# A change to a kernel

A Trainium2 kernel in raw Bass. Each change is traced through the code before it is run; then its result is given, and at the end why.

## The inputs

From the reference program:

~~~python
kernel_name = 'mk_sandwich_d2_jaxref_r8_29ce76'
~~~

The reference program's inputs, by name, type and shape:

~~~text
L0_attn_x: float32 [2, 2048, 128]
L0_attn_Wxproj: float32 [96, 128]
L0_attn_Wdt: float32 [1, 64]
L0_attn_bdt: float32 [1]
L0_attn_Wxs: float32 [16, 128]
L0_attn_A_log: float32 [1, 16]
L0_attn_Wout: float32 [128, 16]
L0_attn_Dp: float32 [128]
L0_ffn_Wg: float32 [8, 128]
L0_ffn_W1: float32 [8, 256, 128]
L0_ffn_W2: float32 [8, 128, 256]
L0_ffn_W3: float32 [8, 256, 128]
L1_attn_gamma: float32 [128]
L1_attn_w_q: float32 [128, 128]
L1_attn_w_kv: float32 [128, 256]
L1_attn_w_out: float32 [128, 128]
L1_ffn_Wg: float32 [8, 128, 512]
L1_ffn_Wu: float32 [8, 128, 512]
L1_ffn_Wd: float32 [8, 512, 128]
L1_ffn_Wr: float32 [128, 8]
~~~

## The kernel

This version passes the check below. Parts that the changes do not touch are left out, as marked.

~~~python
from contextlib import ExitStack
import numpy as np
import concourse.bass as bass
from concourse import mybir
from concourse.bass import ds
F32 = mybir.dt.float32
U32 = mybir.dt.uint32
I32 = mybir.dt.int32
BF16 = mybir.dt.bfloat16
ALU = mybir.AluOpType
ACT = mybir.ActivationFunctionType
AX = mybir.AxisListType
P = 128
NB, L, D = 2, 2048, 128
T = NB * L // P
TB = T // NB
CH = 4
J = TB // CH
W = J * P
NS = 16
E0, CAP, H0 = 8, NB * L // 8, 256
EPS = 1e-5
# ... lines 23 to 38 left out
LEAD = 1
ROWS = D + E0
XG = 12
class Tally:
    def __init__(self, eng, sem):
        self.eng, self.sem, self.base, self.i, self.per, self.k = eng, sem, 0, 0, 0, 0
# ... lines 45 to 50 left out
    def mark(self, ins):
        ins.then_inc(self.sem, 1)
        self.k += 1
        return self.k
    def wait(self, k=None):
        self.eng.wait_ge(self.sem, LEAD + self.i * self.per + (self.base + (self.k if k is None else k)))
def program(nc, inp, outs):
    with ExitStack() as ctx:
        def sb(name, shape, dt=F32):
            return ctx.enter_context(nc.sbuf_tensor(name, shape, dt))
        leading = []
        def sem(name):
            leading.append(ctx.enter_context(nc.semaphore(name)))
            return leading[-1]
        def sw_sem(name):
            return ctx.enter_context(nc.semaphore(name))
        bank = [ctx.enter_context(nc.psum_tensor(f"bank{i}", [P, 512], F32)) for i in range(8)]
# ... lines 68 to 70 left out
        y_dram = nc.dram_tensor("y_dram", [2 * T * P + NT * P + W, D], F32, kind="Internal").ap()
        CON = ("wa", "wxp", "wdt", "bdt", "alog", "wout", "dp", "ident", "wg0")
        LATER = ("blk", "tri", "bits", "low_bit", "quad", "spread", "pcol", "tile128", "emask", "wqkv", "gamma", "wo", "wr", "wo_t",
                 "sums_of", "pairs_of", "one_row", "form_main", "form_rest", "form_pair", "form_one", "mask_head", "tri128", "iota_t", "slot_pad", "choice128", "rev8")
        X = sb("X", [P, NB, CH, W])
        ident = sb("ident", [P, P])
        mhalf = sb("mhalf", [P, 16])
        ones = sb("ones", [P, P])
        arena = sb("arena", [P, 14336])
        def part(at, n, dt=F32):
            v = arena[:, at:at + n]
            return v if dt == F32 else v.bitcast(dt)
# ... lines 83 to 95 stand in the diff
        mv = sb("mv", [P, NB, J, 2])
# ... lines 97 to 111 stand in the diff
        x1T = sb("x1T", [P, NB, W])
        sT = sb("sT", [E0, NB, W])
        wg0 = sb("wg0", [P, E0])
        zero = sb("zero", [P, 4, D])
        blk = sb("blk", [P, P])
        tri = sb("tri", [P, P])
        bits = sb("bits", [P, ROUNDS + 1, 4], U32)
# ... lines 119 to 124 stand in the diff
        onesW = sb("onesW", [P, SEG])
        tile128_b = sb("tile128_b", [P, T], BF16)
        blk_b = sb("blk_b", [P, P], BF16)
        tri_b = sb("tri_b", [P, P], BF16)
# ... lines 129 to 132 left out
        step = sb("step", [P, 1], U32)
# ... lines 134 to 199 left out
        both = part(12032, 128, BF16).rearrange("p (e t) -> p e t", e=E1)
# ... lines 201 to 344 left out
        c_acc = [sw_sem(f"c_added_{k}") for k in range(4)]
        s_pch = sem("pool_chain")
        s_w1 = sem("ffn1_weights")
# ... lines 348 to 354 stand in the diff
        s_dvech = sem("dve_chain")
        s_actch = sem("act_chain")
        s_wdt = sem("wdt_product")
        s_wa = sem("wa_ready")
        s_ea = sem("exp_alog")
        a_var = sem("a_var")
        a_rstd = sem("a_rstd")
        a_xnmr = sem("a_shift")
        a_xn = sem("a_xn")
# ... lines 364 to 369 stand in the diff
        a_hc = sem("a_hc")
        a_y = sem("a_y")
        a_yvar = sem("a_y_var")
        a_yrstd = sem("a_y_rstd")
        a_ynmr = sem("a_y_shift")
        a_yn = sem("a_yn")
        a_x1var = sem("a_x1_var")
        a_x1rstd = sem("a_x1_rstd")
        a_x1n = sem("a_x1n")
        a_x1t_ps = sem("a_x1t_in_psum")
        a_x1t = sem("a_x1t")
        a_st_ps = sem("a_score_rows_in_psum")
        a_st = sem("a_score_rows")
# ... lines 383 to 391 stand in the diff
        def early(g, n):
            return isinstance(g.n, int) and g.n < n
        class Tile:
            def __init__(self, i, k):
                self.n, self.lap, self.ring, self.pair = 4 * i + k, i + k // 4, k % 4, k % 2
        def straight(count, step, lead, lag):
            for s in range(-lead, count + lag):
                step(lambda d: Tile(0, s + d) if 0 <= s + d < count else None)
        def pipeline(eng, count, step, lead, lag, chain=None, per=0):
            def alone(s):
                if chain:
                    chain.begin(0, 0)
                step(lambda d: Tile(0, s + d) if 0 <= s + d < count else None)
# ... lines 405 to 425 left out
        def groups(eng, step, lead, lag, first, chain=None, per=0):
# ... lines 427 to 447 left out
        SCORES = 16 * 2 * NB
# ... lines 449 to 454 left out
        Xv = X[:, :, :, :].rearrange("p b c (j d) -> p c b j d", j=J)
        @block.sync
        def _(sp):
# ... lines 458 to 462 left out
            for c in range(CH):
                for b in range(NB):
                    sp.dma_start(Xv[:, c, b], x_d[c, :, b]).then_inc(s_x[c], 16)
            for name in LATER:
                sp.dma_start(tiles[name][:], inp[name]).then_inc(s_later, 16)
            for c in range(CH):
                for b in range(NB):
                    sp.wait_ge(a_x1n, LEAD + c * 2 + b + 1)
                    sp.dma_start(row_d[c, b, :, :, 0:D], row[:, b]).then_inc(a_rowst, 16)
                for b in range(NB):
                    sp.wait_ge(a_st, LEAD + c * 2 + b + 1)
                    for h in range(2):
                        q = 2 * (CH * b + c) + h
                        sp.dma_start(srch[q:P:16, :], sT[:, b, h * SEG:(h + 1) * SEG]).then_inc(a_scst, 16)
            sp.wait_ge(a_rowst, LEAD + 32 * CH)
            sp.wait_ge(a_scst, LEAD + SCORES * CH)
# ... lines 479 to 483 left out
            for k in range(4):
                sp.wait_ge(c_acc[k], 16 * E0)
# ... lines 486 to 496 left out
            def store_rows(at):
                g = at(0)
                if g:
                    sp.wait_ge(q_row, LEAD + g.n + 1)
                    sp.dma_start(row3_d[ds(g.place, 1)].rearrange("o p j d -> (o p) j d"),
                                 row[:, g.b]).then_inc(q_rowst[g.b], 16)
            groups(sp, store_rows, 0, 0, 0)
            sp.wait_ge(f_weights, LEAD + 2)
            for u in range(2):
                sp.wait_ge(q_rowst[u], LEAD + 16 * CH)
# ... lines 507 to 521 left out
            sp.wait_ge(s_out, LEAD + 16 * NB * CH)
        @block.gpsimd
        def _(pool):
            nc.gpsimd.memset(mhalf[:], -0.5)
            nc.gpsimd.memset(ones[:], 1.0)
            nc.gpsimd.memset(carry[:], 0.0).then_inc(s_fill, 1)
            pool.wait_ge(s_fill, LEAD + 1)
            nc.gpsimd.memset(onesW[:], 1.0)
            nc.gpsimd.memset(zero[:], 0.0).then_inc(s_fill, 1)
# ... lines 531 to 547 stand in the diff
            pc = Tally(pool, s_pch)
            def pool_gate(n):
                pc.wait()
                pc.mark(nc.gpsimd.tensor_tensor(pgate[:, n:n + 1], ones[:, 0:1], ones[:, 0:1], ALU.add))
# ... lines 552 to 555 left out
            def gather0(e):
                pool.wait_ge(c_lst, LEAD + e + 1)
                for k in range(4):
# ... lines 559 to 561 left out
                    nc.gpsimd.indirect_dma_start(xg[:, n % XG], None, x1row_dram,
                                                 bass.IndirectOffsetOnAxis(ap=idx[:, e, k:k + 1].bitcast(U32), axis=0)
                                                 ).then_inc(c_xg[n % 8], 16)
            def add0(e):
# ... lines 566 to 568 left out
                for k in range(4):
                    n = 4 * e + k
                    pool.wait_ge(c_yw, LEAD + n + 1)
                    nc.gpsimd.indirect_dma_start(sum_dram, bass.IndirectOffsetOnAxis(ap=idx[:, e, k:k + 1].bitcast(U32),
                                                                                     axis=0),
# ... lines 574 to 580 left out
            def power(out, u, wait, n, done):
                pool.wait_ge(wait, LEAD + n)
                nc.gpsimd.tensor_tensor(out, ve[:, u], mhalf[:, 0:J], ALU.pow).then_inc(done, 1)
# ... lines 584 to 590 left out
            def key_pass(at):
# ... lines 592 to 598 left out
                if g:
                    power(rstd[:, g.b], g.b, d_xvar, g.n + 1, d_xrstd)
                    pool.wait_ge(d_xrstd, LEAD + g.n + 1)
                    nc.gpsimd.tensor_tensor(std_x2[:, g.b], ve[:, g.b], rstd[:, g.b], ALU.mult).then_inc(d_std, 1)
# ... lines 603 to 614 left out
            for u in range(2):
                pool.wait_ge(q_rowst[u], LEAD + 16 * CH)
            pool.wait_ge(f_wst, LEAD + 16)
            def route(at):
# ... lines 619 to 627 left out
                if o:
# ... lines 629 to 631 left out
                    nc.gpsimd.indirect_dma_start(y_dram, bass.IndirectOffsetOnAxis(ap=sidx1[:, o.n:o.n + 1].bitcast(U32),
                                                                                   axis=0),
                                                 yr[:, o.ring], None).then_inc(f_st[o.ring], 16)
            straight(NT, route, 3, 3)
            def last_factor(at):
# ... lines 637 to 640 left out
                at_least(pool, g_out, g.n - 1)
                pc.mark(nc.gpsimd.tensor_tensor(nmr[:, g.b], mv[:, g.b, :, 0], rstd[:, g.b], ALU.mult))
                pc.wait()
                nc.gpsimd.tensor_tensor(nmr[:, g.b], shift2[:, g.place], nmr[:, g.b], ALU.subtract).then_inc(g_nmr, 1)
            each_group(last_factor, 0)
        @block.scalar
        def _(act):
            ch = Tally(act, s_actch)
            tiles = dict(wa=wa, wxp=wxp, wdt=wdt, bdt=bdt, alog=negA, wout=wout, dp=dp, ident=ident, wg0=wg0)
            for name in CON:
                act.dma_start(tiles[name][:], inp[name]).then_inc(s_const, 16)
            for each in leading[2 * opening // 3:opening]:
                act.sem_inc(each, LEAD)
            act.wait_ge(s_alog, LEAD + 1)
# ... lines 655 to 706 stand in the diff
            act.wait_ge(c_mxps, LEAD + 2)
            nc.scalar.activation(base[:, 2:3], bank[4][:, 0:1], ACT.Copy, scale=-1.0).then_inc(c_ex, 1)
            act.wait_ge(c_ex, LEAD + 1)
            nc.scalar.activation(ex[:], srch[:], ACT.Exp, bias=base[:, 2:3]).then_inc(c_ex, 1)
            def places(e):
                act.wait_ge(c_hotb, LEAD + e + 1)
                at_least(act, c_lps, e - 1)
                nc.scalar.activation(oneB[:, e % 2, :, 0:16], hotB[:, e % 2], ACT.Copy, scale=pcol[:, 0:1]).then_inc(c_valp, 1)
# ... lines 715 to 717 left out
            nc.scalar.activation(wo_wr[:], bank[0][:, E1:2 * E1], ACT.Copy).then_inc(r_wr, 1)
            def move0(at):
                n, m, o = at(1), at(0), at(-1)
                if n:
# ... lines 722 to 724 left out
                    nc.scalar.activation(xgT[:, n.pair], bank[0][:, 0:P], ACT.Copy).then_inc(c_xt, 1)
# ... lines 726 to 728 left out
                if o:
# ... lines 730 to 732 left out
                    nc.scalar.activation(gT[:, o.pair], bank[4 + o.pair][:, 0:H0], ACT.Copy).then_inc(c_gt, 1)
# ... lines 734 to 743 left out
            def key_pass(at):
                g, m = at(1), at(0)
                def evict(j):
                    if m:
# ... lines 748 to 752 left out
                        nc.scalar.activation(kx[:, j, :, P + 1 + HALF:], qkv[:, NV:NKV].rearrange("p (h n) -> p h n", h=HD),
                                             ACT.Copy).then_inc(d_kv, 1)
                        nc.scalar.activation(vx[:, j, :, 1:], qkv[:, 0:NV].rearrange("p (h e) -> p h e", h=HD),
                                             ACT.Copy).then_inc(d_kv, 1)
# ... lines 757 to 759 left out
                if m:
                    act.wait_ge(d_qt, LEAD + m.n + 1)
                    nc.scalar.activation(qT[:, ds(m.place, 1)].rearrange("p o w -> p (o w)"), bank[7][:],
                                         ACT.Copy).then_inc(q_t, 1)
                evict(3)
                if g:
# ... lines 766 to 768 left out
                    normalise(lambda j: xn[:, g.b, j], tokens(g), g.b).then_inc(d_xn, 1)
# ... lines 770 to 772 left out
                    nc.scalar.activation(xnT[:, g.b], bank[0][:], ACT.Copy).then_inc(d_xt, 1)
            groups(act, key_pass, 1, 0, 2)
            def query_pass(at):
# ... lines 776 to 779 left out
                if m:
                    act.wait_ge(q_otps, LEAD + m.n + 1)
                    nc.scalar.activation(oT[:], bank[6][:], ACT.Copy).then_inc(q_ot, 1)
# ... lines 783 to 785 left out
                if l:
                    act.wait_ge(q_out, LEAD + 2 * l.n + 1)
                    nc.scalar.activation(outT[:, 0], bank[3][:], ACT.Copy).then_inc(q_num, 1)
                if n:
# ... lines 790 to 792 left out
                    nc.scalar.activation(pairs[:], bank[RISE[0]][:], ACT.Square, bias=one_row[:, 0:1]).then_inc(q_sq, 1)
            each_group(query_pass, 2)
            for q in range(len(QUARTERS)):
                act.wait_ge(r_one_hots, LEAD + 2 * q + 1)
                nc.scalar.activation(one_hi[:, q, 1].rearrange("p n t -> p (n t)"), one_hi[:, q, 0].rearrange("p n t -> p (n t)"),
                                     ACT.Copy, scale=pcol1[:, 0:1]).then_inc(r_places, 1)
                if q == 0:
                    act.wait_ge(r_choices, LEAD + 2)
                    nc.scalar.activation(top[:, 1], top[:, 1], ACT.Exp).then_inc(f_weights, 1)
            act.wait_ge(s_w1, LEAD + 32)
            act.wait_ge(r_lists, LEAD + 1)
            def move(at):
                k, m = at(2), at(0)
                if k:
# ... lines 807 to 809 left out
                    nc.scalar.activation(xrT[:, k.ring], bank[(0, 7)[k.pair]][:, 0:D], ACT.Copy).then_inc(f_xt, 1)
# ... lines 811 to 813 left out
                if k:
# ... lines 815 to 817 left out
                    nc.scalar.activation(wnow[:, k.pair], wgu[:, ds(e, 1)].rearrange("p o n -> p (o n)"),
                                         ACT.Copy).then_inc(f_w, 1)
            pipeline(act, NT, move, 2, 0)
            x_l = X[:].rearrange("p b c (j d) -> p (b c) j d", j=J)
            def finish(at):
# ... lines 823 to 825 left out
                for j in range(J):
                    last = nc.scalar.activation(x_l[:, g.place, j], x_l[:, g.place, j], ACT.Identity,
                                                bias=nmr[:, g.b, j:j + 1])
# ... lines 829 to 831 left out
        def _(dve):
            ch = Tally(dve, s_dvech)
            def stats(src, b, mean_var, out, ready):
                nc.vector.memset(gate[:], 0.0)
                for j in range(J):
                    last = nc.vector.bn_stats(st[:, b, j], src(j))
                ch.mark(last)
# ... lines 839 to 854 stand in the diff
            nc.vector.tensor_scalar(negA[:], negA[:], 85.0, None, ALU.min).then_inc(s_alog, 1)
            nc.vector.tensor_scalar(diagD[:], ident[:], dp[:, 0:1], None, ALU.mult)
            dve.wait_ge(s_ea, LEAD + 1)
            nc.vector.tensor_scalar(negA[:], negA[:], -1.0, None, ALU.mult)
# ... lines 859 to 919 stand in the diff
            def count(thr, out, junk):
                return nc.vector.tensor_scalar(junk[:], srch[:], thr.bitcast(F32), None, ALU.is_ge, ALU.add, accum_out=out)
            ch.begin(0, 0)
# ... lines 923 to 925 left out
            ch.mark(nc.vector.memset(step[:], 0))
            ch.wait()
            dve.wait_ge(a_scst, LEAD + SCORES * CH)
            count(step[:], cntb[:, 0:1], hit).then_inc(c_cnt, 1)
            nc.vector.tensor_reduce(cg[:, 3:4], srch[:], AX.X, ALU.max).then_inc(c_mx, 1)
            dve.wait_ge(c_tot, LEAD + 1)
            ch.mark(nc.vector.tensor_scalar(step[:].bitcast(I32), total[:, 0:1], float(CAP), -1.0, ALU.is_lt, ALU.mult))
            ch.wait()
            ch.mark(nc.vector.tensor_tensor(cand[:, 0], bits[:, 0], step[:].to_broadcast([P, 4]), ALU.bitwise_xor))
            ch.wait()
            def spread_max():
# ... lines 937 to 940 left out
                nc.vector.tensor_copy(mrow[:, 1].rearrange("p (e s) -> p e s", e=E0),
                                      mrow[:, 0, 0:E0].unsqueeze(2).to_broadcast([1, E0, 16])).then_inc(c_mx, 1)
# ... lines 943 to 959 left out
            count(cand[:, 1, 1:2], cntb[:, 0:1], hit).then_inc(c_cnt, 1)
# ... lines 961 to 1059 left out
            def stats1(src, u, ready):
# ... lines 1061 to 1071 left out
                if ready is not None:
                    last.then_inc(ready, 1)
# ... lines 1074 to 1076 left out
            def shift(u, wait, n, done):
                dve.wait_ge(wait, LEAD + n)
                nc.vector.scalar_tensor_tensor(nmr[:, u], mv[:, u, :, 0], -1.0, rstd[:, u], ALU.mult,
                                               ALU.mult).then_inc(done, 1)
# ... lines 1081 to 1093 left out
            def key_pass(at):
# ... lines 1095 to 1114 left out
                if g:
# ... lines 1116 to 1118 left out
                    for j in range(J):
                        xc = xl[:, ds(g.place, 1), j].rearrange("p o d -> p (o d)")
# ... lines 1121 to 1147 left out
            def do(ins):
                ch.mark(ins)
                ch.wait()
            def add_logits(m):
                ts = slice(J * m.place, J * m.place + J)
                nc.vector.tensor_tensor(tmp[:, 0:J], bank[6][:, 0:J * E1].rearrange("p (j e) -> p j e", j=J),
                                        rstd[:, m.b].unsqueeze(2).to_broadcast([P, J, E1]), ALU.mult).then_inc(q_lgc, 1)
# ... lines 1155 to 1169 left out
            def mix(m):
                for j in range(J):
                    xc = xl[:, m.place, j]
# ... lines 1173 to 1313 left out
            def finish(at):
                m, l = at(0), at(-1)
                if m:
                    dve.wait_ge(g_sum, LEAD + m.n + 1)
                    at_least(dve, g_nmr, m.n - 1)
# ... lines 1319 to 1321 left out
                if l:
                    dve.wait_ge(g_rstd, LEAD + l.n + 1)
                    for j in range(J):
                        last = nc.vector.scalar_tensor_tensor(xl[:, l.place, j], bank[l.n][:, j * P:(j + 1) * P],
                                                              rstd[:, l.b, j:j + 1], xl[:, l.place, j], ALU.mult, ALU.add)
                    last.then_inc(g_x, 1)
            each_group(finish, 1)
        @block.tensor
        def _(pe):
            for each in leading[opening:] + leading[0:opening // 3]:
                pe.sem_inc(each, LEAD)
# ... lines 1333 to 1379 stand in the diff
                nc.tensor.matmul(bank[7][:, 0:columns], blk_b[:], cntb[:, 0:columns], start=True, stop=True).then_inc(c_tot, 1)
            total(0, 1)
            nc.tensor.matmul(bank[0][:, 0:E1], ones[:], wr[:], start=True, stop=True).then_inc(r_wr, 1)
            pe.wait_ge(c_mx, LEAD + 1)
            nc.tensor.transpose(bank[3][0:1, 0:P], cg[:, 3:4], ident[:]).then_inc(c_mxps, 1)
            for r in range(ROUNDS):
                total(r + 1, 3)
                if r == 2:
                    pe.wait_ge(c_mx, LEAD + 2)
                    nc.tensor.matmul(bank[4][:, 0:1], mrow[:, 1], ones[0:1, 0:1], start=True, stop=True).then_inc(c_mxps, 1)
# ... lines 1390 to 1402 left out
            nc.tensor.matmul(bank[6][:, 8:16], ones[:], wst[:, 1], start=True, stop=True).then_inc(c_mxps, 1)
# ... lines 1404 to 1425 left out
            def experts0(at):
# ... lines 1427 to 1429 left out
                if n:
# ... lines 1431 to 1433 left out
                    nc.tensor.transpose(bank[0][:, 0:P], xg[:, n.n % XG, 0:D], ident[:]).then_inc(c_xtps, 1)
# ... lines 1435 to 1463 left out
            def key_pass(at):
# ... lines 1465 to 1471 left out
                def accumulate(a, j):
                    if a:
                        pe.wait_ge(d_prod, LEAD + J * a.n + (j + 1))
                        pe.wait_ge(d_kv, LEAD + 2 * (J * a.n + j) + 2)
                        for g_ in range(2):
                            for q in range(4):
                                h = HEAD_AT[g_][q]
                                last = nc.tensor.matmul(bank[3 + a.b][32 * q:32 * q + DH + 1, g_ * NF:(g_ + 1) * NF],
                                                        vx[:, j, h, 0:DH + 1], kx[:, j, h, 0:NF], start=False, stop=False,
                                                        skip_group_check=True)
# ... lines 1482 to 1504 left out
            def form_state():
# ... lines 1506 to 1511 left out
                for b in range(NB):
                    pe.wait_ge(d_sumsT, LEAD + b + 1)
                    rest = sumsT[0:NR, b, 1]
                    nc.tensor.matmul(bank[3 + b][:, 0:2 * P], form_main[:], sumsT[:, b, 0], start=True, stop=False,
                                     skip_group_check=True)
# ... lines 1517 to 1526 left out
            def query_pass(at):
                n, l, m = at(0), at(-1), at(-2)
                def rise(which):
                    for c, h in enumerate(ROUND[which]):
                        s_ = slice(32 * (h // 2), 32 * (h // 2) + 32)
# ... lines 1532 to 1557 left out
                if l:
                    for turn in range(2):
                        for u in range(2):
                            half = slice(64 * u, 64 * u + 64)
                            k_ = (turn + u + 1) % 2
                            last = nc.tensor.matmul(bank[3 + u][:], state_x[half, l.b, k_],
                                                    qT[half, l.place] if k_ else pairs[half], start=False, stop=(turn == 1),
                                                    skip_group_check=True)
# ... lines 1566 to 1608 left out
            def experts(at):
                n, m, o = at(2), at(0), at(-1)
                if n:
# ... lines 1612 to 1614 left out
                    nc.tensor.transpose(bank[(0, 7)[n.pair]][:, 0:D], xr[:, n.ring, 0:D], ident[:]).then_inc(f_xtps, 1)
                if m:
# ... lines 1617 to 1620 left out
                    for first, done in ((1, f_gate), (3, f_up)):
# ... lines 1622 to 1625 left out
                        last.then_inc(done, 1)
# ... lines 1627 to 1643 left out
def kernel(**inputs):
# ... lines 1645 to 1648 left out
    wa = np.zeros((D, NB, P), np.float32)
# ... lines 1650 to 1652 left out
    wout = np.zeros((32, NB, D), np.float32)
# ... lines 1654 to 1693 left out
    form_pair[0, 32] = 1
    arrays = {
        "x": g["L0_attn_x"].reshape(T * P, D),
        "wa": wa,
# ... lines 1698 to 1705 stand in the diff
        "blk": np.kron(np.eye(E0), np.ones((16, 16))).astype(np.float32),
        "tri": np.kron(np.eye(E0), np.triu(np.ones((16, 16)), 1)).astype(np.float32),
        "bits": np.repeat(np.array([[[0, 1 << low, 2 << low, 3 << low] for low in range(29, 0, -2)] + [[0, 1, 0, 0]]],
                                   np.uint32), P, axis=0),
        "low_bit": np.repeat(2.0 ** np.arange(29, 0, -2, dtype=np.float32)[None], P, axis=0),
        "quad": np.tile(np.kron(np.eye(4), np.ones((1, 4))), (P // 4, 1)).astype(np.float32),
        "spread": np.repeat(np.eye(32, dtype=np.float32), 4, axis=1),
        "pcol": np.arange(P, dtype=np.float32)[:, None],
        "tile128": np.repeat(P * np.arange(T, dtype=np.float32)[None], P, axis=0),
        "emask": np.repeat(np.eye(E0, dtype=np.float32), 16, axis=0),
        "w13": np.concatenate([g["L0_ffn_W1"], g["L0_ffn_W3"]], axis=1).transpose(2, 0, 1),
# ... lines 1717 to 1748 left out
~~~

## The check

Each version is built for the chip and then run in the instruction-level simulator with its race detector on. The run must end, and the outputs must be finite and agree with the reference within bounds. A version can fail by a data race, a semaphore race, a deadlock, NaN or inf, wrong values, a read of memory that it has not written, or a refusal by the build. The simulator fills memory that was never written with NaN and refuses most reads of bytes that still belong to an earlier tile.

## Change 1, to the kernel above

~~~diff
--- before.py
+++ after.py
@@ -83,13 +83,14 @@
         arena2 = sb("arena2", [P, 2848])
         def small(at, n):
             return arena2[:, at:at + n]
-        az, ez, lz, rz, dz, dtt, abar, bx, hh, hc = (arena[0:32, k * W:(k + 1) * W] for k in range(10))
+        az, ez, lz, rz, dz, dtt, abar, bx, hh, hc, cst = (arena[:, k * W:(k + 1) * W] for k in range(11))
+        decay = az
         wa = sb("wa", [P, NB, P])
         wxp = sb("wxp", [64, P])
         wdt = sb("wdt", [64, NS])
         bdt = sb("bdt", [32, 1])
-        negA = sb("negA", [32, 1])
-        wout = sb("wout", [32, NB, P])
+        negA = sb("negA", [P, 1])
+        wout = sb("wout", [P, NB, P])
         dp = sb("dp", [P, 1])
         diagD = sb("diagD", [P, P])
         st = sb("st", [P, NB, J, 6])
@@ -97,15 +98,12 @@
         ve = sb("ve", [P, NB, J])
         rstd = sb("rstd", [P, NB, J])
         nmr = sb("nmr", [P, NB, J])
-        mvx = sb("mvx", [P, NB, J, 2])
-        vex = sb("vex", [P, NB, J])
-        rstdx = sb("rstdx", [P, NB, J])
-        nmrx = sb("nmrx", [P, NB, J])
         xnf = sb("xnf", [P, 2, 2 * W])
         xn = xnf[:, 0].rearrange("p (b j d) -> p b j d", b=NB, j=J)
-        xnTA = part(10 * W, 2 * NB * W).rearrange("p (u b w) -> p u b w", u=2, b=NB)
+        xnA = xnf[:].rearrange("p u (b j d) -> p u b j d", b=NB, j=J)
+        xnTA = part(11 * W, CH * NB * W).rearrange("p (c b w) -> p c b w", c=CH, b=NB)
         xnT = xnf[:, 1].rearrange("p (b w) -> p b w", b=NB)
-        carry = sb("carry", [32, 1])
+        carry = sb("carry", [P, 1])
         gate = sb("gate", [P, 1])
         yn = sb("yn", [P, NB, J, P])
         row = sb("row", [P, NB, J, D])
@@ -119,6 +117,10 @@
         low_bit = sb("low_bit", [P, ROUNDS])
         srch = sb("srch", [P, SEG])
         hit = sb("hit", [P, SEG])
+        mvx = hit[:, 0:64].rearrange("p (c b j s) -> p c b j s", c=CH, b=NB, j=J)
+        vex, rstdx, nmrx = (hit[:, 64 + 32 * k:96 + 32 * k].rearrange("p (c b j) -> p c b j", c=CH, b=NB) for k in range(3))
+        mvy = hit[:, 160:176].rearrange("p (b j s) -> p b j s", b=NB, j=J)
+        vey, rstdy, nmry = (hit[:, 176 + 8 * k:184 + 8 * k].rearrange("p (b j) -> p b j", b=NB) for k in range(3))
         eq = sb("eq", [P, SEG])
         rank = sb("rank", [P, SEG])
         sel = sb("sel", [P, SEG])
@@ -348,7 +350,7 @@
         s_w0 = sem("ffn0_weights")
         opening = len(leading)
         s_const = sem("const_loaded")
-        s_alog = sem("alog_loaded")
+        s_alog = sem("alog_clipped")
         s_x = [sem(f"x_loaded_{c}") for c in range(CH)]
         s_later = sem("later_constants_loaded")
         s_fill = sem("constants_filled")
@@ -364,6 +366,7 @@
         a_xt_ps = sem("a_xt_in_psum")
         a_xt = sem("a_xt")
         a_proj = sem("a_proj")
+        a_abs = sem("a_magnitudes")
         a_lz = sem("a_softplus_parts")
         a_dt = sem("a_dt")
         a_bar = sem("a_bar")
@@ -383,9 +386,8 @@
         a_rowst = sem("a_rows_stored")
         a_scst = sem("a_scores_stored")
         s_out = sem("out_stored")
-        def chunks(step):
-            for c in range(-2, CH):
-                step(c)
+        PROJ = (2, 7)
+        YBANK = ((3, 4), (2, 7))
         def at_least(eng, signal, n):
             if n > 0:
                 eng.wait_ge(signal, LEAD + n)
@@ -531,17 +533,15 @@
             for each in leading[opening // 3:2 * opening // 3]:
                 pool.sem_inc(each, LEAD)
             pool.wait_ge(s_fill, LEAD + 2)
-            def factors(c):
-                for b in range(NB):
-                    if c + 2 < CH:
-                        pool.wait_ge(a_var, LEAD + (c + 2) * 2 + b + 1)
-                        nc.gpsimd.tensor_tensor(rstdx[:, b], vex[:, b], mhalf[:, 0:J], ALU.pow).then_inc(a_rstd, 1)
-                for var, done in ((a_yvar, a_yrstd), (a_x1var, a_x1rstd)):
+            for c in range(CH):
+                for b in range(NB):
+                    pool.wait_ge(a_var, LEAD + c * 2 + b + 1)
+                    nc.gpsimd.tensor_tensor(rstdx[:, c, b], vex[:, c, b], mhalf[:, 0:J], ALU.pow).then_inc(a_rstd, 1)
+            for c in range(CH):
+                for var, of, factor, done in ((a_yvar, vey, rstdy, a_yrstd), (a_x1var, ve, rstd, a_x1rstd)):
                     for b in range(NB):
-                        if c >= 0:
-                            pool.wait_ge(var, LEAD + c * 2 + b + 1)
-                            nc.gpsimd.tensor_tensor(rstd[:, b], ve[:, b], mhalf[:, 0:J], ALU.pow).then_inc(done, 1)
-            chunks(factors)
+                        pool.wait_ge(var, LEAD + c * 2 + b + 1)
+                        nc.gpsimd.tensor_tensor(factor[:, b], of[:, b], mhalf[:, 0:J], ALU.pow).then_inc(done, 1)
             for t in range(T // 4):
                 pool.dma_start(sum_dram.rearrange("(t k p) d -> t p k d", p=P, k=4)[t], zero[:]).then_inc(c_zst, 16)
             pool.wait_ge(c_zst, 16 * T // 4)
@@ -655,52 +655,46 @@
             nc.scalar.activation(negA[:], negA[:], ACT.Exp).then_inc(s_ea, 1)
             act.wait_ge(s_fill, LEAD + 1)
             ch.begin(0, 0)
-            def map_a(c):
-                if 0 <= c + 1 < CH:
-                    act.wait_ge(a_dt, LEAD + c + 2)
-                    at_least(act, a_hc, c + 1)
-                    nc.scalar.activation(abar[:], dz[:], ACT.Exp).then_inc(a_bar, 1)
-                for b in range(NB):
-                    if c >= 0:
+            for c in range(CH + 2):
+                for b in range(NB):
+                    if c < CH:
+                        act.wait_ge(a_xnmr, LEAD + c * 2 + b + 1)
+                        at_least(act, a_xt_ps, (c - 2) * 2 + b + 1)
+                        for j in range(J):
+                            last = nc.scalar.activation(xnA[:, c % 2, b, j], Xv[:, c, b, j], ACT.Identity,
+                                                        bias=nmrx[:, c, b, j:j + 1], scale=rstdx[:, c, b, j:j + 1])
+                        last.then_inc(a_xn, 1)
+                for b in range(NB):
+                    if 1 <= c <= CH:
+                        act.wait_ge(a_xt_ps, LEAD + (c - 1) * 2 + b + 1)
+                        nc.scalar.activation(xnTA[:, c - 1, b], bank[b][:], ACT.Copy).then_inc(a_xt, 1)
+                if c >= 2:
+                    act.wait_ge(a_proj, LEAD + c - 1)
+                    nc.scalar.activation(az[32 * (c - 2):32 * (c - 1)], bank[PROJ[c % 2]][0:32, :], ACT.Abs,
+                                         bias=bdt[:, 0:1]).then_inc(a_abs, 1)
+            act.wait_ge(a_abs, LEAD + CH)
+            ch.mark(nc.scalar.activation(ez[:], az[:], ACT.Exp, scale=-1.0))
+            ch.wait()
+            nc.scalar.activation(lz[:], ez[:], ACT.Ln, bias=ones[:, 0:1]).then_inc(a_lz, 1)
+            act.wait_ge(a_dt, LEAD + CH + 1)
+            nc.scalar.activation(abar[:], dz[:], ACT.Exp).then_inc(a_bar, 1)
+            for c in range(CH + 1):
+                for b in range(NB):
+                    if c < CH:
                         act.wait_ge(a_ynmr, LEAD + c * 2 + b + 1)
                         for j in range(J):
-                            last = nc.scalar.activation(yn[:, b, j], bank[3 + b][:, j * P:(j + 1) * P], ACT.Identity,
-                                                        bias=nmr[:, b, j:j + 1], scale=rstd[:, b, j:j + 1])
+                            last = nc.scalar.activation(yn[:, b, j], bank[YBANK[c % 2][b]][:, j * P:(j + 1) * P], ACT.Identity,
+                                                        bias=nmry[:, b, j:j + 1], scale=rstdy[:, b, j:j + 1])
                         last.then_inc(a_yn, 1)
-                for b in range(NB):
-                    if c + 2 < CH:
-                        act.wait_ge(a_xnmr, LEAD + (c + 2) * 2 + b + 1)
-                        at_least(act, a_xt_ps, (c + 1) * 2 + b + 1)
-                        for j in range(J):
-                            last = nc.scalar.activation(xn[:, b, j], Xv[:, c + 2, b, j], ACT.Identity,
-                                                        bias=nmrx[:, b, j:j + 1], scale=rstdx[:, b, j:j + 1])
-                        last.then_inc(a_xn, 1)
-                for b in range(NB):
-                    if c + 2 < CH:
-                        act.wait_ge(a_xt_ps, LEAD + (c + 2) * 2 + b + 1)
-                        at_least(act, a_y, (c + 1) * 2)
-                        nc.scalar.activation(xnTA[:, c % 2, b], bank[b][:], ACT.Copy).then_inc(a_xt, 1)
-                if c + 2 < CH:
-                    act.wait_ge(a_proj, LEAD + c + 3)
-                    at_least(act, a_dt, c + 2)
-                    z = bank[2][0:32, :]
-                    ch.mark(nc.scalar.activation(az[:], z, ACT.Abs, bias=bdt[:, 0:1]))
-                    nc.scalar.activation(rz[:], z, ACT.Relu, bias=bdt[:, 0:1])
-                    ch.wait()
-                    ch.mark(nc.scalar.activation(ez[:], az[:], ACT.Exp, scale=-1.0))
-                    ch.wait()
-                    nc.scalar.activation(lz[:], ez[:], ACT.Ln, bias=ones[0:32, 0:1]).then_inc(a_lz, 1)
-                for b in range(NB):
-                    if c >= 0:
-                        act.wait_ge(a_x1t_ps, LEAD + c * 2 + b + 1)
-                        at_least(act, a_st_ps, c * 2)
+                if c:
+                    for b in range(NB):
+                        act.wait_ge(a_x1t_ps, LEAD + (c - 1) * 2 + b + 1)
+                        at_least(act, a_st_ps, (c - 2) * 2 + b + 1)
                         nc.scalar.activation(x1T[:, b], bank[5 + b][:], ACT.Copy).then_inc(a_x1t, 1)
-                for b in range(NB):
-                    if c >= 0:
-                        act.wait_ge(a_st_ps, LEAD + c * 2 + b + 1)
-                        at_least(act, a_scst, SCORES * c)
+                    for b in range(NB):
+                        act.wait_ge(a_st_ps, LEAD + (c - 1) * 2 + b + 1)
+                        at_least(act, a_scst, SCORES * (c - 1))
                         nc.scalar.activation(sT[:, b], bank[b][0:E0, :], ACT.Copy).then_inc(a_st, 1)
-            chunks(map_a)
             ch.end(1)
             act.wait_ge(r_wr, LEAD + 1)
             nc.scalar.activation(wr_mean[:], bank[0][:, 0:E1], ACT.Copy, scale=-1.0 / D).then_inc(r_wr, 1)
@@ -839,16 +833,15 @@
                 ch.wait()
                 nc.vector.memset(gate[:], 0.0)
                 for j in range(J):
-                    last = nc.vector.bn_aggr(mean_var[:, b, j], st[:, b, j])
+                    last = nc.vector.bn_aggr(mean_var[:, j], st[:, b, j])
                 ch.mark(last)
                 ch.wait()
-                nc.vector.tensor_scalar(out[:, b], mean_var[:, b, :, 1], EPS, None, ALU.add).then_inc(ready, 1)
+                nc.vector.tensor_scalar(out, mean_var[:, :, 1], EPS, None, ALU.add).then_inc(ready, 1)
             ch.begin(0, 0)
             def first_stats(c):
-                for b in range(NB):
-                    dve.wait_ge(s_x[c], LEAD + 32)
-                    at_least(dve, a_xn, (c - 1) * 2 + b + 1)
-                    stats(lambda j: Xv[:, c, b, j], b, mvx, vex, a_var)
+                dve.wait_ge(s_x[c], LEAD + 32)
+                for b in range(NB):
+                    stats(lambda j: Xv[:, c, b, j], b, mvx[:, c, b], vex[:, c, b], a_var)
             dve.wait_ge(s_out, LEAD + 0)
             first_stats(0)
             dve.wait_ge(s_const, LEAD + 16 * len(CON))
@@ -859,61 +852,75 @@
             dve.wait_ge(s_wdt, LEAD + 1)
             nc.vector.tensor_copy(wa[:, 0, 0:NS], bank[7][:, 0:NS])
             nc.vector.tensor_copy(wa[:, 1, NS:2 * NS], bank[7][:, 0:NS]).then_inc(s_wa, 1)
-            PJ = bank[2]
-            def vector_a(c):
-                if -1 <= c < CH - 2:
-                    first_stats(c + 2)
-                if 0 <= c + 1 < CH:
-                    dve.wait_ge(a_lz, LEAD + c + 2)
-                    ch.mark(nc.vector.tensor_scalar(dz[:], ez[:], 1.0, 1.0, ALU.add, ALU.subtract))
-                    ch.wait()
-                    ch.mark(nc.vector.tensor_tensor(dz[:], ez[:], dz[:], ALU.subtract))
-                    ch.wait()
-                    ch.mark(nc.vector.tensor_tensor(dz[:], dz[:], lz[:], ALU.add))
-                    ch.wait()
-                    ch.mark(nc.vector.tensor_tensor(dtt[:], dz[:], rz[:], ALU.add))
-                    ch.wait()
-                    nc.vector.tensor_scalar(dz[:], dtt[:], negA[:, 0:1], -200.0, ALU.mult, ALU.max).then_inc(a_dt, 1)
-                if c >= 0:
+            def parts(c):
+                dve.wait_ge(a_proj, LEAD + c + 1)
+                proj, s_ = bank[PROJ[c % 2]], slice(32 * c, 32 * c + 32)
+                ch.mark(nc.vector.tensor_copy(bx[s_], proj[32:64, :]))
+                nc.vector.tensor_copy(cst[s_], proj[64:96, :])
+                ch.wait()
+                nc.vector.tensor_tensor(bx[s_], bx[s_], proj[96:128, :], ALU.mult)
+                dve.wait_ge(a_abs, LEAD + c + 1)
+                nc.vector.tensor_scalar(rz[s_], proj[0:32, :], bdt[:, 0:1], 0.0, ALU.add, ALU.max).then_inc(a_dt, 1)
+            def do(ins):
+                ch.mark(ins)
+                ch.wait()
+            for c in range(CH + 2):
+                if 1 <= c < CH:
+                    first_stats(c)
+                for b in range(NB):
+                    if c < CH:
+                        dve.wait_ge(a_rstd, LEAD + c * 2 + b + 1)
+                        nc.vector.scalar_tensor_tensor(nmrx[:, c, b], mvx[:, c, b, :, 0], -1.0, rstdx[:, c, b], ALU.mult,
+                                                       ALU.mult).then_inc(a_xnmr, 1)
+                if c >= 2:
+                    parts(c - 2)
+            nc.vector.memset(carry[0:32], 0.0)
+            dve.wait_ge(a_dt, LEAD + CH)
+            dve.wait_ge(a_lz, LEAD + 1)
+            do(nc.vector.tensor_scalar(dz[:], ez[:], 1.0, 1.0, ALU.add, ALU.subtract))
+            do(nc.vector.tensor_tensor(dz[:], ez[:], dz[:], ALU.subtract))
+            do(nc.vector.tensor_tensor(dz[:], dz[:], lz[:], ALU.add))
+            do(nc.vector.tensor_tensor(dtt[:], dz[:], rz[:], ALU.add))
+            nc.vector.tensor_scalar(dz[:], dtt[:], negA[:, 0:1], -200.0, ALU.mult, ALU.max).then_inc(a_dt, 1)
+            do(nc.vector.tensor_tensor(bx[:], bx[:], dtt[:], ALU.mult))
+            dve.wait_ge(a_bar, LEAD + 1)
+            do(nc.vector.tensor_tensor_scan(hh[:], abar[:], bx[:], 0.0, ALU.mult, ALU.add))
+            do(nc.vector.tensor_tensor_scan(decay[:], abar[:], zero[:].rearrange("p k d -> p (k d)"), 1.0, ALU.mult, ALU.add))
+            do(nc.vector.tensor_copy(carry[32:64], hh[0:32, W - 1:W]))
+            for c in (1, 2):
+                s_, n_ = slice(32 * c, 32 * c + 32), slice(32 * c + 32, 32 * c + 64)
+                do(nc.vector.scalar_tensor_tensor(carry[n_], decay[s_, W - 1:W], carry[s_, 0:1], hh[s_, W - 1:W], ALU.mult,
+                                                  ALU.add))
+            do(nc.vector.scalar_tensor_tensor(hh[:], decay[:], carry[:, 0:1], hh[:], ALU.mult, ALU.add))
+            nc.vector.tensor_tensor(hc[:], hh[:], cst[:], ALU.mult).then_inc(a_hc, 1)
+            def rows(c, b):
+                dve.wait_ge(a_x1rstd, LEAD + c * 2 + b + 1)
+                at_least(dve, a_rowst, c * 32)
+                at_least(dve, a_x1t_ps, (c - 1) * 2 + b + 1)
+                for j in range(J):
+                    last = nc.vector.tensor_scalar(row[:, b, j], Xv[:, c, b, j], mv[:, b, j, 0:1], rstd[:, b, j:j + 1],
+                                                   ALU.subtract, ALU.mult)
+                last.then_inc(a_x1n, 1)
+            def y_shift(c, b):
+                dve.wait_ge(a_yrstd, LEAD + c * 2 + b + 1)
+                nc.vector.scalar_tensor_tensor(nmry[:, b], mvy[:, b, :, 0], -1.0, rstdy[:, b], ALU.mult,
+                                               ALU.mult).then_inc(a_ynmr, 1)
+            for c in range(CH + 1):
+                if c < CH:
                     for b in range(NB):
                         dve.wait_ge(a_y, LEAD + c * 2 + b + 1)
-                        stats(lambda j: bank[3 + b][:, j * P:(j + 1) * P], b, mv, ve, a_yvar)
-                    for b in range(NB):
-                        dve.wait_ge(a_yrstd, LEAD + c * 2 + b + 1)
-                        nc.vector.scalar_tensor_tensor(nmr[:, b], mv[:, b, :, 0], -1.0, rstd[:, b], ALU.mult,
-                                                       ALU.mult).then_inc(a_ynmr, 1)
-                for b in range(NB):
-                    if c + 2 < CH:
-                        dve.wait_ge(a_rstd, LEAD + (c + 2) * 2 + b + 1)
-                        at_least(dve, a_xn, (c + 1) * 2 + b + 1)
-                        nc.vector.scalar_tensor_tensor(nmrx[:, b], mvx[:, b, :, 0], -1.0, rstdx[:, b], ALU.mult,
-                                                       ALU.mult).then_inc(a_xnmr, 1)
-                if 0 <= c + 1 < CH:
-                    ch.mark(nc.vector.tensor_tensor(bx[:], dtt[:], PJ[32:64, :], ALU.mult))
-                    ch.wait()
-                    ch.mark(nc.vector.tensor_tensor(bx[:], bx[:], PJ[96:128, :], ALU.mult))
-                    ch.wait()
-                    dve.wait_ge(a_bar, LEAD + c + 2)
-                    ch.mark(nc.vector.tensor_tensor_scan(hh[:], abar[:], bx[:], carry[:, 0:1], ALU.mult, ALU.add))
-                    ch.wait()
-                    nc.vector.tensor_copy(carry[:], hh[:, W - 1:W])
-                    at_least(dve, a_y, (c + 1) * 2)
-                    nc.vector.tensor_tensor(hc[:], hh[:], PJ[64:96, :], ALU.mult).then_inc(a_hc, 1)
-                if c >= 0:
-                    for b in range(NB):
+                        stats(lambda j: bank[YBANK[c % 2][b]][:, j * P:(j + 1) * P], b, mvy[:, b], vey[:, b], a_yvar)
+                for b in range(NB):
+                    if c:
+                        rows(c - 1, b)
+                    if c < CH:
+                        y_shift(c, b)
+                for b in range(NB):
+                    if c < CH:
                         dve.wait_ge(a_yn, LEAD + c * 2 + b + 1)
                         xc = Xv[:, c, b]
-                        ch.mark(nc.vector.tensor_tensor(xc, xc, yn[:, b], ALU.add))
-                        ch.wait()
-                        stats(lambda j: Xv[:, c, b, j], b, mv, ve, a_x1var)
-                    for b in range(NB):
-                        dve.wait_ge(a_x1rstd, LEAD + c * 2 + b + 1)
-                        at_least(dve, a_rowst, c * 32)
-                        for j in range(J):
-                            last = nc.vector.tensor_scalar(row[:, b, j], Xv[:, c, b, j], mv[:, b, j, 0:1],
-                                                           rstd[:, b, j:j + 1], ALU.subtract, ALU.mult)
-                        last.then_inc(a_x1n, 1)
-            chunks(vector_a)
+                        do(nc.vector.tensor_tensor(xc, xc, yn[:, b], ALU.add))
+                        stats(lambda j: Xv[:, c, b, j], b, mv[:, b], ve[:, b], a_x1var)
             ch.end(1)
             dve.wait_ge(s_later, LEAD + 16 * len(LATER))
             total = bank[7]
@@ -1333,47 +1340,61 @@
             pe.wait_ge(s_const, LEAD + 16 * len(CON))
             nc.tensor.matmul(bank[7][:, 0:NS], wxp[:], wdt[:], start=True, stop=True).then_inc(s_wdt, 1)
             pe.wait_ge(s_wa, LEAD + 1)
-            def products_a(c):
-                def outputs(b):
-                    if 0 <= c + 1 < CH:
-                        pe.wait_ge(a_hc, LEAD + c + 2)
-                        at_least(pe, a_yn, (c + 1) * 2)
-                        for j in range(J):
-                            y = bank[3 + b][:, j * P:(j + 1) * P]
-                            nc.tensor.matmul(y, xnTA[:, (c + 1) % 2, b, j * P:(j + 1) * P], diagD[:], start=True, stop=False)
-                            last = nc.tensor.matmul(y, hc[:, j * P:(j + 1) * P], wout[:, b], start=False, stop=True)
-                        last.then_inc(a_y, 1)
-                for b in range(NB):
-                    if c + 2 < CH:
-                        pe.wait_ge(a_xn, LEAD + (c + 2) * 2 + b + 1)
-                        at_least(pe, a_st, c * 2)
-                        at_least(pe, a_xt, (c + 2) * 2)
-                        for j in range(J):
-                            last = nc.tensor.transpose(bank[b][:, j * P:(j + 1) * P], xn[:, b, j], ident[:])
-                        last.then_inc(a_xt_ps, 1)
+            def turn(c):
+                for b in range(NB):
+                    pe.wait_ge(a_xn, LEAD + c * 2 + b + 1)
+                    at_least(pe, a_xt, (c - 1) * 2 + b + 1)
+                    for j in range(J):
+                        last = nc.tensor.transpose(bank[b][:, j * P:(j + 1) * P], xnA[:, c % 2, b, j], ident[:])
+                    last.then_inc(a_xt_ps, 1)
+            def project(c):
+                at_least(pe, a_abs, c - 1)
+                at_least(pe, a_dt, c - 1)
+                for b in range(NB):
+                    pe.wait_ge(a_xt, LEAD + c * 2 + b + 1)
+                    last = nc.tensor.matmul(bank[PROJ[c % 2]][:], wa[:, b], xnTA[:, c, b], start=(b == 0), stop=(b == NB - 1))
+                last.then_inc(a_proj, 1)
+            for c in range(CH + 1):
+                if c < CH:
+                    turn(c)
+                if c:
+                    project(c - 1)
+            def skips(c):
+                at_least(pe, a_abs, CH if c % 2 else 0)
+                at_least(pe, a_dt, CH if c % 2 else 0)
+                for b in range(NB):
+                    at_least(pe, a_yn, (c - 2) * 2 + b + 1)
+                    for j in range(J):
+                        nc.tensor.matmul(bank[YBANK[c % 2][b]][:, j * P:(j + 1) * P], xnTA[:, c, b, j * P:(j + 1) * P], diagD[:],
+                                         start=(j == 0), stop=False, skip_group_check=True)
+            def outputs(c):
+                s_ = slice(32 * c, 32 * c + 32)
+                for b in range(NB):
+                    for j in range(J):
+                        last = nc.tensor.matmul(bank[YBANK[c % 2][b]][:, j * P:(j + 1) * P], hc[s_, j * P:(j + 1) * P],
+                                                wout[s_, b], start=False, stop=True, skip_group_check=True)
+                    last.then_inc(a_y, 1)
+            def scores(c):
+                for b in range(NB):
+                    pe.wait_ge(a_x1n, LEAD + c * 2 + b + 1)
+                    at_least(pe, a_x1t, (c - 1) * 2 + b + 1)
+                    for j in range(J):
+                        last = nc.tensor.transpose(bank[5 + b][:, j * P:(j + 1) * P], row[:, b, j], ident[:])
+                    last.then_inc(a_x1t_ps, 1)
+                for b in range(NB):
+                    pe.wait_ge(a_x1t, LEAD + c * 2 + b + 1)
+                    at_least(pe, a_st, (c - 1) * 2 + b + 1)
+                    nc.tensor.matmul(bank[b][0:E0, :], wg0[:], x1T[:, b], start=True, stop=True).then_inc(a_st_ps, 1)
+            skips(0)
+            skips(1)
+            pe.wait_ge(a_hc, LEAD + 1)
+            outputs(0)
+            outputs(1)
+            for c in range(CH):
+                scores(c)
                 if c + 2 < CH:
-                    at_least(pe, a_hc, c + 2)
-                    for b in range(NB):
-                        pe.wait_ge(a_xt, LEAD + (c + 2) * 2 + b + 1)
-                        last = nc.tensor.matmul(bank[2][:], wa[:, b], xnTA[:, c % 2, b], start=(b == 0), stop=(b == NB - 1))
-                    last.then_inc(a_proj, 1)
-                outputs(0)
-                outputs(1)
-                for b in range(NB):
-                    if c >= 0:
-                        pe.wait_ge(a_x1n, LEAD + c * 2 + b + 1)
-                        at_least(pe, a_x1t, c * 2)
-                        for j in range(J):
-                            last = nc.tensor.transpose(bank[5 + b][:, j * P:(j + 1) * P], row[:, b, j], ident[:])
-                        last.then_inc(a_x1t_ps, 1)
-                for b in range(NB):
-                    if c >= 0:
-                        pe.wait_ge(a_x1t, LEAD + c * 2 + b + 1)
-                        if c + 2 < CH:
-                            pe.wait_ge(a_xt, LEAD + (c + 2) * 2 + b + 1)
-                        at_least(pe, a_st, c * 2)
-                        nc.tensor.matmul(bank[b][0:E0, :], wg0[:], x1T[:, b], start=True, stop=True).then_inc(a_st_ps, 1)
-            chunks(products_a)
+                    skips(c + 2)
+                    outputs(c + 2)
             pe.wait_ge(s_later, LEAD + 16 * len(LATER))
             def total(r, columns):
                 pe.wait_ge(c_cnt, LEAD + r + 2)
@@ -1698,8 +1719,8 @@
         "wxp": wxp[:64],
         "wdt": np.repeat(g["L0_attn_Wdt"].T, NS, axis=1),
         "bdt": np.repeat(g["L0_attn_bdt"][None], 32, axis=0),
-        "alog": np.concatenate([g["L0_attn_A_log"].T] * NB, axis=0),
-        "wout": wout,
+        "alog": np.concatenate([g["L0_attn_A_log"].T] * (NB * CH), axis=0),
+        "wout": np.concatenate([wout] * CH, axis=0),
         "dp": g["L0_attn_Dp"][:, None],
         "ident": np.eye(P, dtype=np.float32),
         "wg0": g["L0_ffn_Wg"].T,
~~~

### Trace

1. The hunks in order.
- Arena: eleven [128, 512] slices az..cst; `decay = az`; negA, wout and carry grow to 128 partitions.
- xnA views both halves of xnf; xnTA moves to column 5632 with four chunks.
- mvx, vex, rstdx, nmrx, mvy, vey, rstdy and nmry become views of hit.
- New semaphore a_abs; `PROJ = (2, 7)`, `YBANK = ((3, 4), (2, 7))`; chunks() removed.
- Pool: all a_rstd powers first, then the y and x1 powers.
- ACT, DVE and PE: projections for all chunks, one 128-partition scan, then a per-chunk output loop.
- Host: alog repeated 8 times, wout 4 times.

2. Shapes. T = 32, TB = 16, J = 4, W = 512, SEG = 256. cst ends at column 5632, and xnTA adds 4·2·512 = 4096, ending at 9728 of 14336. The hit views use 64 + 96 + 16 + 24 = 200 of 256 columns. alog is 16·8 = 128 rows; wout is 32·4 = 128. Other users of arena columns 7168–9728 are left out, so nothing is inferred about them.

3. Are hit's views dead before `count(..., hit)` overwrites them? The last outside reader is ACT's yn(3,1), through nmry and rstdy. DVE passes `dve.wait_ge(a_yn, LEAD + c * 2 + b + 1)` at 8 first. Pool's reads end with a_yrstd, which y_shift awaits.

4. First stage, run by hand. ACT does xn(0); then xn(1), xT(0); then xn(2), xT(1), abs(0). PE does turn(0); turn(1), project(0); turn(2), project(1). xn(2) overwrites half 0 after a_xt_ps ≥ b+1, which is turn(0,b). turn(1,b) needs a_xt ≥ b+1, given by xT(0,b). project(2) reuses bank 2 after a_abs ≥ 1 and a_dt ≥ 1, given by abs(0) and parts(0). project(4) does not exist. Every wait points to earlier work. Bank 7's first tenant, the wxp product, was read before s_wa.

5. Do ACT and DVE collide in a projection bank? ACT's Abs reads partitions 0–31. DVE reads 32–63, 64–95 and 96–127 without waiting for it, and touches 0–31 only after `dve.wait_ge(a_abs, LEAD + c + 1)`. The Trainium skill's PSUM page states that collisions arise per bank and 32-partition quadrant, and that different quadrants of one bank ran clean.

6. Operand legality in parts and the carry chain. `bx[s_], bx[s_], proj[96:128, :]` has one SBUF and one PSUM input. The carry instruction reads decay, carry and hh all at s_ and writes n_, so no two SBUF inputs start in different quadrants. Starts are 0, 32, 64, 96. Scan inputs all start at partition 0.

7. Is zero written before the decay scan? DVE has no direct s_fill wait here. Pool executes `pool.wait_ge(s_fill, LEAD + 2)` before any a_rstd, and DVE waited on a_rstd, so zero and Pool's carry fill both precede. zero's 4·128 elements equal W. DVE's memset of carry[0:32] likewise follows Pool's fill.

8. Arithmetic. hh scans each chunk from 0 and decay is the running product of abar from 1. carry[32:64] is chunk 0's last hh; carry[64:96] = decay·carry + hh for chunk 1; carry[96:128] follows from chunk 2. Adding decay·carry reproduces the old sequential scan. Each DVE step in this chain whose result the next DVE step reads is inside do(), which waits. decay overwrites az after a_lz, which ACT raises once its Exp of az is done.
bx, cst and rz are consumed after a_dt ≥ 4, and abar after a_bar.

9. PSUM accumulation. In skips, j = 0 has start=True and clears the whole bank's bits; j = 1..3 land on clear bits and overwrite disjoint columns. outputs then adds with start=False where bits are set. No other group opens in the bank between. skips uses all 128 rows and each outputs call only one row tile, its bank never shared by two 32-row tiles without a full-row pass between. The different-row-tile hazard does not arise, because between two outputs calls to one bank PE waits in skips for a_yn, which follows DVE's a_y wait on the earlier call.

10. Bank reuse. skips(1) takes banks 2 and 7 after a_abs ≥ 4 and a_dt ≥ 4, when every projection reader has finished. skips(2) takes banks 3 and 4 after a_yn ≥ 1 and 2; ACT's yn follows a_ynmr, which follows DVE's statistics of that bank. skips(3) waits for a_yn ≥ 3 and 4. Scores use banks 0 and 1, whose last reads project(3) awaited.

11. Second stage for deadlock. DVE c=0: y statistics, shift, x1. c=1: rows(0), shift(1), x1(1). ACT c=1: yn(1), x1T(0), sT(0). PE: scores(0) needs a_x1n(0), then a_x1t from ACT c=1, then skips(2) and outputs(2). DVE c=2 gets a_y(2); rows(1) needs a_rowst ≥ 32 from SP's two chunk-0 stores. SP reaches chunk 1 after a_st(0), already given. At the end rows(3) needs a_rowst ≥ 96; SP's chunk-2 stores need a_st(1), given by ACT c=2. ACT c=4 finishes x1T(3) and sT(3). No cycle appears.

12. Could per-b buffers be overwritten early? row: a_rowst and a_x1t_ps guard both readers. x1T: a_st_ps for chunk c−2. sT: a_scst ≥ 64(c−1), four 16-count stores per chunk. yn(c+1): a_ynmr follows DVE's add for c. rstdy: a_yvar(c) follows both a_yn(c−1) waits. rstd and mv: x1 statistics for c follow rows(c−1). The DMA waits are full totals; later stores depend on them having passed.

13. a_abs is created after `opening` and before s_out, so PE gives it LEAD with the rest.

14. Weighing: no fault was found on the printed lines. The riskiest new access is DVE's read of a projection bank beside ACT's Abs, closed by the disjoint quadrants and the a_abs wait. What remains is hidden arena tenants. The version is expected to pass.

Verdict before the run: it passes the check (chance of passing: 82 in 100).

### Result

The version passed the check. It also gave the right result on a Trainium2 chip.

## Why change 1 passed

A near version failed with a data race:

~~~text
PsumBankConflict: PSUM bank conflict (core 0): Activation READ(bank2) and the earlier DVE READ(bank2) both use PSUM bank 2, partitions 0-31, and nothing orders them: the earlier instruction is DVE instruction #110 and engine Activation is only synchronized with DVE instructions through #109.
[cut]
~~~

From that version to this one:

~~~diff
--- before.py
+++ after.py
@@ -856,9 +856,10 @@
                 dve.wait_ge(a_proj, LEAD + c + 1)
                 proj, s_ = bank[PROJ[c % 2]], slice(32 * c, 32 * c + 32)
-                nc.vector.tensor_scalar(rz[s_], proj[0:32, :], bdt[:, 0:1], 0.0, ALU.add, ALU.max)
                 ch.mark(nc.vector.tensor_copy(bx[s_], proj[32:64, :]))
                 nc.vector.tensor_copy(cst[s_], proj[64:96, :])
                 ch.wait()
-                nc.vector.tensor_tensor(bx[s_], bx[s_], proj[96:128, :], ALU.mult).then_inc(a_dt, 1)
+                nc.vector.tensor_tensor(bx[s_], bx[s_], proj[96:128, :], ALU.mult)
+                dve.wait_ge(a_abs, LEAD + c + 1)
+                nc.vector.tensor_scalar(rz[s_], proj[0:32, :], bdt[:, 0:1], 0.0, ALU.add, ALU.max).then_inc(a_dt, 1)
             def do(ins):
                 ch.mark(ins)
@@ -867,6 +868,4 @@
                 if 1 <= c < CH:
                     first_stats(c)
-                if c >= 2:
-                    parts(c - 2)
                 for b in range(NB):
                     if c < CH:
@@ -874,4 +873,6 @@
                         nc.vector.scalar_tensor_tensor(nmrx[:, c, b], mvx[:, c, b, :, 0], -1.0, rstdx[:, c, b], ALU.mult,
                                                        ALU.mult).then_inc(a_xnmr, 1)
+                if c >= 2:
+                    parts(c - 2)
             nc.vector.memset(carry[0:32], 0.0)
             dve.wait_ge(a_dt, LEAD + CH)
@@ -1366,5 +1367,5 @@
                     for j in range(J):
                         nc.tensor.matmul(bank[YBANK[c % 2][b]][:, j * P:(j + 1) * P], xnTA[:, c, b, j * P:(j + 1) * P], diagD[:],
-                                         start=True, stop=False, skip_group_check=True)
+                                         start=(j == 0), stop=False, skip_group_check=True)
             def outputs(c):
                 s_ = slice(32 * c, 32 * c + 32)
~~~

The most fragile place is the projection bank, which two engines read in one round. ACT's `ACT.Abs` reads `bank[PROJ[c % 2]][0:32, :]` after `a_proj`. DVE's `rz` instruction reads the same partitions, also after `a_proj`. Here `dve.wait_ge(a_abs, LEAD + c + 1)` stands before the `rz` read, so Abs has finished. DVE's other reads start at 32, 64 and 96, in other quadrants.

The near version issued the `rz` read first, with no wait on `a_abs`. Its message names bank 2, partitions 0-31, ACT READ against DVE READ; #110 is likely that `tensor_scalar`. The rule stands in the message and in the Trainium skill's PSUM page: reads by two engines in one bank and quadrant collide, on the chip too.

The wait needs two companions. `a_dt` now sits on the `rz` read, so `project(c + 2)` cannot refill the bank before it. `parts(c - 2)` now follows the `a_xnmr` increments: ACT's `abs(0)` comes after `xn(2)`, which needs `a_xnmr` of chunk 2. With `parts(0)` ahead of that increment and waiting on `a_abs`, DVE and ACT would wait on each other (not run).

The trace in hindsight. The forecast was right. Step 5 covers the reported race: disjoint quadrants for three DVE reads and the `a_abs` wait for the fourth, which is what the near version lacked. Step 9 covers the last hunk, a separate matter that the message does not report: with `start=True` at every j, each later j would clear the bits of the earlier columns, and `outputs` would overwrite them instead of adding.



Step 4 gave the ACT and PE orders but not DVE's, so it left unwritten that `a_xnmr` for chunk c is raised before `parts(c - 2)`; the printed loop has that order.

Steps 2 and 14 left open the unseen tenants of arena columns 7168–9728; the passing run settles that for the check, and the right result on the chip agrees.

To carry over. When ACT and DVE both read a matmul result from one PSUM bank, check every shared 32-partition quadrant for a semaphore between the two reads. Then check that the added wait does not stand ahead of an increment which the other engine needs first.
